# A change to a kernel

A Trainium2 kernel in raw Bass. Each change is traced through the code before it is run; then its result is given, and at the end why.

## The kernel

This version passes the check below. Parts that the changes do not touch are left out, as marked.

~~~python
import concourse.bass as bass
from concourse import mybir
from contextlib import ExitStack
def sandwich_kernel(nc, dense, adj_rows, adj_cols, adj_vals, wq, wk, wv_w, wv_b, qkv_w, wq_t, wk_t, out_w, out_b,
                    conv_pad, keys_t, w1_t, b1_t, w2_t, b2, rw_t, rb, out):
    fp32 = mybir.dt.float32
    bf16 = mybir.dt.bfloat16
    fp16 = mybir.dt.float16
    i32 = mybir.dt.int32
    ALU = mybir.AluOpType
    ACT = mybir.ActivationFunctionType
    AX = mybir.AxisListType
    P = 128
    B, N, D = dense.shape
    NT = N // P
    T = B * NT
    H, DH, L = 8, 64, 32
    LW = N // L
# ... lines 19 to 28 left out
    EG = 8
    EACT = 2
    NG = EC // EG
    QK = wq.shape[1]
    NS = 3
    E, TOPK = keys_t.shape[1], 4
    F = w1_t.shape[2]
    FC = F // P
    EPS = 1e-5
    S = 2
    TS = T // S
    JT = TS * TOPK
    NI = JT + E - 1
    JALL, IALL = S * JT, S * NI
    XW = D + 2 * E
# ... lines 44 to 52 stand in the diff
    POOL_PRE = NT + 1
    LANES_ACT = TS - 2
    ctx = ExitStack()
    with ctx:
        def sb(name, shape, dt=fp32):
            return ctx.enter_context(nc.sbuf_tensor(name, shape, dt))
        def sem(name):
            return ctx.enter_context(nc.semaphore(name))
        x = sb("x", [P, T, D])
        xn = sb("xn", [P, T, D])
        xnT = sb("xnT", [P, T * P])
        value = sb("value", [P, T, D])
# ... lines 65 to 86 left out
        ident = sb("ident", [P, P])
# ... lines 88 to 94 left out
        eps_c = sb("eps_c", [P, 2])
        of_table = sb("of_table", [P, 3])
        zeros = sb("zeros", [P, N], bf16)
# ... lines 98 to 100 left out
        stats = sb("stats", [P, T, 6])
        mv = sb("mv", [P, T, 2])
        std = sb("std", [P, T])
        rstd = sb("rstd", [P, T])
        xlT = sb("xlT", [P, B * L])
        EDGE_OC, EDGE_OR = EDGES // 2, EDGES // 2 + NT * EG * P
        WB = F + FC
        shared = sb("shared", [P, max(EDGE_OR + EG * N, E * (WB + FC * D))])
        colb = shared[:, 0:EDGE_OC].bitcast(fp16)
        oh_c = shared[:, EDGE_OC:EDGE_OR].bitcast(bf16).rearrange("p (a c n) -> p a c n", a=2, c=NT)
        oh_r = shared[:, EDGE_OR:EDGE_OR + EG * N].bitcast(bf16).rearrange("p (a j n) -> p a j n", a=2, j=EG)
# ... lines 112 to 120 left out
        BH = B // S
# ... lines 122 to 166 left out
        shift = sb("shift", [P, T])
        nmr = sb("nmr", [P, T])
# ... lines 169 to 173 left out
        logits, tmp_e, k0, k1, k2, k3, pos_e = [of_att(TE).rearrange("p (t e) -> p t e", t=TS) for _ in range(7)]
        chosen = pos_e
        after = attf[:, 0:JT * E // 2].bitcast(bf16).rearrange("p (j e) -> p j e", e=E)
# ... lines 177 to 179 left out
        pos, lane, tile_of, pos_i, lane_i = [of_att(TS * TOPK).rearrange("p (t k) -> p t k", t=TS) for _ in range(5)]
# ... lines 181 to 184 left out
        yk_0 = attf[:, 0:3 * TOPK * YW].rearrange("p (a k n) -> p a k n", a=3, k=TOPK)
        gates = attf[:, 3 * TOPK * YW:3 * TOPK * YW + TE].rearrange("p (t e) -> p t e", t=TS)
        x2n = sb("x2n", [P, T])
# ... lines 188 to 192 left out
        code = sb("code", [P, T])
        row_of = sb("row_of", [P, T])
        place = sb("place", [P, JT])
        ncode = sb("ncode", [P, T])
# ... lines 197 to 200 left out
        xd = [nc.dram_tensor(f"xd{h}", [P * TS, XW], fp32, kind="Internal").ap() for h in range(S)]
        yd = nc.dram_tensor("yd", [TOPK * P * T, D], fp32, kind="Internal").ap()
        xT_ring = xnT[:, 0:2 * N].rearrange("p (a n) -> p a n", a=2)
        xrow = xnT[:, 2 * N:2 * N + TS * XW].rearrange("p (t w) -> p t w", w=XW)
        tot, cum = [xnT[:, 7 * N + i * TE:7 * N + (i + 1) * TE].rearrange("p (e t) -> p e t", e=E) for i in range(2)]
        HOT = TOPK * P // 2
        hot_lane, hot_tile, away = [[
            m[:, a:a + n * k * w // 2].bitcast(fp16).rearrange("p (a k n) -> p a k n", a=n, k=k)
            for n, (m, a) in zip(ns, at)] for ns, k, w, at in (
                (HB, TOPK, P, ((early, 0), (xnT, 0))),
                ((TS, HB[1]), TOPK, JT, ((early, 3 * SLOTS * D // 2), (xnT, HB[1] * HOT))),
                (HB, 1, P, ((early, HB[0] * HOT), (xnT, 7 * N))))]
        khots = attf[:, 2 * TE:(2 + TOPK) * TE].rearrange("p (k t e) -> p k t e", k=TOPK, t=TS)
        khot_pos = xnT[:, 0:TOPK * TE].rearrange("p (k t e) -> p k t e", k=TOPK, t=TS)
        scaled = xnT[:, 2 * N:2 * N + TS * D].rearrange("p (t d) -> p t d", d=D)
        part_of = [early[:, 2 * N + k * TE:2 * N + (k + 1) * TE].rearrange("p (t e) -> p t e", t=TS) for k in range(TOPK)]
        xgT = early[:, 0:SLOTS * D].rearrange("p (a d) -> p a d", a=SLOTS)
        yg = early[:, SLOTS * D:2 * SLOTS * D].rearrange("p (a d) -> p a d", a=SLOTS)
        idx_src, idx_dst = [early[:, 2 * SLOTS * D + i * JALL:2 * SLOTS * D + (i + 1) * JALL].bitcast(mybir.dt.uint32)
                            for i in range(2)]
        valf = value[:, :, :].rearrange("p t d -> p (t d)")
        work = [0]
# ... lines 223 to 229 stand in the diff
        zero_r = attf[:, 3 * TOPK * YW + TE:3 * TOPK * YW + 2 * TE]
        w1_now = shared[:, 0:WR * WB].rearrange("p (a f) -> p a f", a=WR)
        w1b = nc.dram_tensor("w1b", [P, E, WB], fp32, kind="Internal").ap()
        mask = [attf[:, 3 * TOPK * YW - JT * E // 2:3 * TOPK * YW].bitcast(bf16).rearrange("p (j e) -> p j e", e=E),
                sb("mask_1", [P, JT, E], bf16)]
# ... lines 235 to 242 stand in the diff
        bank = [ctx.enter_context(nc.psum_tensor(f"bank{i}", [P, 512], fp32)) for i in range(8)]
        x_in = [sem(f"x_in{i}") for i in range(4)]
        wv_in, wqkv_in, wt_in, encw_in, band_in = [sem(s) for s in (
            "wv_in", "wqkv_in", "wt_in", "encw_in", "band_in")]
        edge_in, col_moved, ffnc_in = [sem(s) for s in ("edge_in", "col_moved", "ffnc_in")]
        w_in = sem("w_in")
        const_step, const_ready = sem("const_step"), sem("const_ready")
        dve_step, act_step = sem("dve_step"), sem("act_step")
        stat_ready, std_ready, xn_ready, xnT_ps, xnT_ready, val_ps, val_ready, xl_ready = [sem(s) for s in (
            "stat_ready", "std_ready", "xn_ready", "xnT_ps", "xnT_ready", "val_ps", "val_ready", "xl_ready")]
        xl_ps, ql_ps, ql_ready, kl_ps, kl_ready, v_ps, v_ready = [sem(s) for s in (
            "xl_ps", "ql_ps", "ql_ready", "kl_ps", "kl_ready", "v_ps", "v_ready")]
        a2_ps, row_shift, row_exp = [sem(s) for s in ("a2_ps", "row_shift", "row_exp")]
        r_ps, r1_ready, r3_ready, s3_ps, s3_max, p3_ready, p3T_ps, p3T_ready, a3v_ps, a3v_ready = [sem(s) for s in (
            "r_ps", "r1_ready", "r3_ready", "s3_ps", "s3_max", "p3_ready", "p3T_ps", "p3T_ready", "a3v_ps", "a3v_ready")]
        xnT_odd, p1_ready, p1T_ps, p1T_ready = [sem(s) for s in ("xnT_odd", "p1_ready", "p1T_ps", "p1T_ready")]
        xT_ready = sem("xT_ready")
        band_ps, band_ready = sem("band_ps"), sem("band_ready")
        xT_ps, max_ready, max_ps, ohr_act = [sem(s) for s in ("xT_ps", "max_ready", "max_ps", "ohr_act")]
        pz_ps, t_ready, pzT_ready, tz_ps, zn_ps, z_ready, zT_ready = [sem(s) for s in (
            "pz_ps", "t_ready", "pzT_ready", "tz_ps", "zn_ps", "z_ready", "zT_ready")]
        m_ps, m_ready, conv_ps, outT_ready, xg_ps, enc0_ready, enc_ready = [sem(s) for s in (
            "m_ps", "m_ready", "conv_ps", "outT_ready", "xg_ps", "enc0_ready", "enc_ready")]
        encT_k_q_ps, encT_ready, q_ready, ksp_ready = [sem(s) for s in (
            "encT_k_q_ps", "encT_ready", "q_ready", "ksp_ready")]
        colT_need, colT_ps, colT_ready = [sem(s) for s in ("colT_need", "colT_ps", "colT_ready")]
        ohc_ready, ohr_ready, kg_ps, kv_ready, kvu_ready, kvr_ready, kvs_ready, g_done = [sem(s) for s in (
            "ohc_ready", "ohr_ready", "kg_ps", "kv_ready", "kvu_ready", "kvr_ready", "kvs_ready",
            "g_done")]
        alpha_ps, arow_ready, aexp_ready = [sem(s) for s in ("alpha_ps", "arow_ready", "aexp_ready")]
        alpha_ready, gated_done, sw_ready, x2_ready, norm_ready, value_sum = [sem(s) for s in (
            "alpha_ready", "gated_done", "sw_ready", "x2_ready", "norm_ready", "value_sum")]
        comb_ready, ksq_ps, logit_ps, lshift, lexp = [sem(s) for s in (
            "comb_ready", "ksq_ps", "logit_ps", "lshift", "lexp")]
        xd_done, chosen_ready, prefix_ps, bexp_ready, bexp_ps, exp_ready = [sem(s) for s in (
            "xd_done", "chosen_ready", "prefix_ps", "bexp_ready", "bexp_ps", "exp_ready")]
        hot_ready, hot_used = sem("hot_ready"), sem("hot_used")
# ... lines 280 to 286 stand in the diff
        yk_in, pool_done = [sem(f"yk_in{i}") for i in range(3 + len(YCUTS) - 1)], sem("pool_done")
        out_ready, out_done = sem("out_ready"), sem("out_done")
        block = ctx.enter_context(nc.Block())
        def tok(t):
            return slice(t * P, (t + 1) * P)
        def loaded(b):
            return min(b, 2 + b // 4)
        def freed(eng, sem, count):
            if count > 0:
                eng.wait_ge(sem, count)
# ... lines 297 to 308 left out
        def x2T_bank(b):
            return bank[b % 2] if b < BH else bank[5]
        def bias_bank(q):
            return bank[2 + 4 * (q % 2)] if q < 4 else bank[4]
        def expert(eng, i):
            at = i // NI * P + i % NI
            _, e = nc.values_load_multi_w_load_instructions(
                exp_row[0:1, at:at + 1], engines=[eng.engine], min_val=0, max_val=E - 1,
# ... lines 317 to 322 left out
        def over_part(ap, t, h):
            return over_b(ap, t)[:, h * BH:(h + 1) * BH, :]
        def tiles(h):
            return slice(h * TS, (h + 1) * TS)
        def yk_at(h, c):
# ... lines 328 to 344 stand in the diff
            return t if t < TS else t % HB[1]
        @block.sync
        def _(sp):
            for b, e in ((0, 1), (1, 2), (2, 4), (4, B)):
                sp.dma_start(x[:, b * NT:e * NT, :],
# ... lines 350 to 370 left out
            sp.dma_start(w1b[:, :, F:WB], b1_t).then_inc(w_in, 16)
# ... lines 372 to 381 left out
            def store_rows(h):
                sp.wait_ge(xn_ready, B + (h + 1) * BH)
# ... lines 384 to 390 left out
            def first_weights(i):
                e = expert(sp, i)
                freed(sp, h_ready, i - WR + 1)
                sp.dma_start(w1_now[:, i % WR, :], w1b[:, bass.ds(e, 1), :].rearrange("p a f -> p (a f)"))\
                  .then_inc(w1_in[i % WR], 16)
            def finish(i):
                j = i - NI - 16
                if j == 0:
                    for s in range(RING):
                        sp.wait_ge(y_out[s], 16 * JT // RING)
                if 0 <= j < 3 * YCHUNKS and j % 3 == 0:
                    c = j // 3
                    freed(sp, yk_used, c - 2)
                    sp.dma_start(yk_0[:, c % 3, :, :], stored(0)[:, :, c * YW:(c + 1) * YW])\
                      .then_inc(yk_at(0, c)[0], 16)
# ... lines 406 to 418 left out
            for s in range(RING):
                sp.wait_ge(y_out[s], 16 * JALL // RING)
            for c, (t, e) in enumerate(zip(YCUTS, YCUTS[1:])):
                sp.dma_start(yk[:, :, t * D:e * D], stored(1)[:, :, t * D:e * D]).then_inc(yk_at(1, c)[0], 16)
            for b in range(BH, B):
                result(b)
            sp.wait_ge(out_done, 16 * B)
        @block.gpsimd
        def _(pool):
            steps = [0]
            def step(ins):
                steps[0] += 1
                ins.then_inc(const_step, 1)
                pool.wait_ge(const_step, steps[0])
# ... lines 433 to 474 left out
            for t in range(NT):
                if t == 0:
                    pool.wait_ge(gated_done, NT)
                elif t == 1:
                    pool.wait_ge(x2_ready, BH)
# ... lines 480 to 482 left out
                step(pool.tensor_tensor(out=xl[1][:, t, :, :], in0=xl[1][:, t, :, :], in1=over_part(xn, t, 1),
                                        op=ALU.subtract))
                step(pool.tensor_tensor(out=xl[1][:, t, :, :], in0=xl[1][:, t, :, :], in1=sg[1][:, t, :, :],
                                        op=ALU.mult))
                pool.tensor_tensor(out=over_part(xn, t, 1), in0=over_part(xn, t, 1), in1=xl[1][:, t, :, :],
                                   op=ALU.add).then_inc(pool_done, 1)
# ... lines 489 to 491 left out
            pool.sem_inc(pool_done, 1)
            pool.wait_ge(lexp, TOPK)
# ... lines 494 to 496 left out
            step(pool.tensor_tensor(out=xrow[:, :, D + E:XW], in0=part_of[1][:, :, :], in1=part_of[3][:, :, :], op=ALU.add))
# ... lines 498 to 500 left out
                .then_inc(gates_ready, 1)
            pool.tensor_tensor(out=gates[:, :, :], in0=gates[:, :, :],
                               in1=gsum[:, tiles(0)].unsqueeze(2).broadcast_to([P, TS, E]), op=ALU.mult)\
                .then_inc(gates_ready, 1)
# ... lines 505 to 515 stand in the diff
            pool.wait_ge(pool_done, POOL_PRE)
            pool.wait_ge(idx_ready, 1)
            pool.wait_ge(xd_done, 16)
            for n in range(JT):
                rows(n)
                if n >= BEHIND:
                    results(n - BEHIND)
            for m in range(JT - BEHIND, JT - BEHIND_2):
# ... lines 524 to 528 left out
                results(n - BEHIND_2)
            for n in range(JT + BEHIND_2, JT + BEHIND):
                rows(n)
            for n in range(JT + BEHIND, JALL):
                rows(n)
# ... lines 534 to 552 stand in the diff
            def step(ins):
                steps[0] += 1
                ins.then_inc(act_step, 1)
                act.wait_ge(act_step, steps[0])
            act.wait_ge(const_ready, 1)
            def table(n, function):
                act.activation(of_table[:, n:n + 1], eps_c[:, 0:1], function)
# ... lines 560 to 564 left out
            def deviation(b):
                act.wait_ge(stat_ready, b + 1)
                act.activation(std[:, b * NT:(b + 1) * NT], mv[:, b * NT:(b + 1) * NT, 1], ACT.Sqrt,
                               bias=eps_c[:, 0:1]).then_inc(std_ready, 1)
            def normalise(b, to):
                for t in range(b * NT, (b + 1) * NT):
                    ins = act.activation(to[:, t, 0:D], x[:, t, :], ACT.Identity, bias=nmr[:, t:t + 1],
                                         scale=rstd[:, t:t + 1])
# ... lines 573 to 577 left out
            for b in range(B):
                if b + 1 < B:
                    deviation(b + 1)
                act.wait_ge(norm_ready, b + 1)
                normalise(b, xn)
                if b % 2 == 1:
                    xnT_copy(b - 1)
            table(0, ACT.Exp)
# ... lines 586 to 598 left out
            for c in range(2):
                act.wait_ge(ql_ps, c + 1)
                act.activation(qlT[:, 2 * c:2 * c + 2, :].rearrange("p c n -> p (c n)"), bank[4 + c][:, :], ACT.Copy,
                               scale=DH ** -0.5 / LW).then_inc(ql_ready, 1)
# ... lines 603 to 644 left out
            act.activation(q_tok[:, :, :].rearrange("p t q -> p (t q)"), bank[2][:, 0:NT * QK], ACT.Copy,
                           scale=QK ** -0.5).then_inc(q_ready, 1)
# ... lines 647 to 652 left out
            def row_distances(pair, s, used=True):
                if used:
                    act.wait_ge(ohr_act, 4 * pair + 2 * s)
                for a in range(EACT):
                    ins = act.activation(row_away[:, a, :], iota_r[:, :], ACT.Abs, scale=-1.0,
                                         bias=idx_f[:, 0, bass.ds((2 * pair + s) * EG + EG - EACT + a, 1)])
                ins.then_inc(ohr_act, 1)
            def last_rows(pair, s):
                act.wait_ge(ohr_act, 4 * pair + 2 * s + 1)
                ins = act.activation(oh_r[:, s, EG - EACT:EG, :], row_away[:, :, :], ACT.Relu, bias=ones[:, 0:1],
                                     scale=-1.0).then_inc(ohr_act, 1)
# ... lines 664 to 697 left out
            def part_std(h, n, quarter):
                act.wait_ge(stat_ready, B + n)
                act.activation(std[:, tiles(h)], mv[:, tiles(h), 1], ACT.Sqrt, bias=eps_c[:, quarter:quarter + 1])\
                   .then_inc(std_ready, 1)
            def x2T_copy(b):
                act.wait_ge(xnT_ps, B + b + 1)
                act.activation(xT_ring[:, b % 2, :], x2T_bank(b)[:, :], ACT.Copy).then_inc(xnT_ready, 1)
            def row(t, b):
                ins = act.activation(xrow[:, t % TS, 0:D], x[:, t, :], ACT.Identity, bias=nmr[:, t:t + 1],
                                     scale=rstd[:, t:t + 1])
# ... lines 708 to 712 left out
            def hot_lanes(t):
                h, s = t // TS, t % HB[t // TS]
                freed(act, hot_used, t - HB[h] + 1)
                step(act.activation(away[h][:, s, 0, :], iota_r[:, 0:P], ACT.Abs, scale=-1.0,
                                    bias=lane[:, t % TS, TOPK - 1:TOPK]))
                act.activation(hot_lane[h][:, s, TOPK - 1, :], away[h][:, s, 0, :], ACT.Relu,
                               bias=code[:, t:t + 1], scale=ncode[:, t:t + 1]).then_inc(hot_lane_ready, 1)
# ... lines 720 to 724 left out
            def gT_copy(h):
                act.wait_ge(gT_ps, 5 * h + 1)
                act.activation(gT[:, :, :].rearrange("p q n -> p (q n)"), bank[4][:, TE:2 * TE], ACT.Copy)\
                   .then_inc(gT_ready, 1)
            def bias_copy(q):
                h = q // 4
                act.wait_ge(gT_ps, 5 * h + q % 4 + 2)
                act.activation(xn[:, q * NT:(q + 1) * NT, :].rearrange("p t d -> p (t d)"), bias_bank(q)[:, :],
                               ACT.Copy).then_inc(gT_ready, 1)
# ... lines 734 to 738 left out
            act.wait_ge(norm_ready, B + 1)
# ... lines 740 to 747 left out
            for q in range(BH):
                bias_copy(q)
            table(2, ACT.Gelu)
            def prepare(i):
                if i == 8:
                    part_std(1, 3, 1)
                elif i in (15, 17, 19, 21):
                    x2T_copy(BH + (i - 15) // 2)
                elif i == 22:
                    part_std(1, 4, 0)
                elif 25 <= i < 25 + TS:
                    t = TS + i - 25
                    if t == TS:
                        act.wait_ge(norm_ready, B + 2)
# ... lines 762 to 769 left out
            def finish(i):
# ... lines 771 to 775 left out
                elif j == 46:
                    part_std(0, 5, 0)
                elif 49 <= j < 49 + TS:
                    t = j - 49
                    if t == 0:
                        act.wait_ge(norm_ready, B + 3)
                    last_norm(t)
            def gelu(i):
                act.wait_ge(up_ps, i + 1)
                freed(act, down_ps, i - 1)
                for c in range(FC):
                    ins = act.activation(hT[:, i % 2, tok(c)], bank[2 + i % 2][:, tok(c)], ACT.Gelu,
                                         bias=w1_now[:, i % WR, F + c:F + c + 1])
# ... lines 789 to 794 left out
            def last_norm(t):
                ins = act.activation(xn[:, t, :], xn[:, t, :], ACT.Identity, bias=nmr[:, t:t + 1],
                                     scale=rstd[:, t:t + 1])
                if t % NT == NT - 1:
                    ins.then_inc(value_sum, 1)
# ... lines 800 to 802 left out
            for i in range(IALL):
                gelu(i)
                for n in range(brought(i), brought(i + 1)):
                    xT_copy(n)
                if i < NI:
# ... lines 808 to 817 stand in the diff
            v = nc.vector
            def step(ins):
                steps[0] += 1
                ins.then_inc(dve_step, 1)
                dve.wait_ge(dve_step, steps[0])
            def row_stats(src, t, last):
                for i in t:
                    ins = v.bn_stats(stats[:, i, :], src[:, i, :])
                step(ins)
                for i in t:
                    ins = v.bn_aggr(mv[:, i, :], stats[:, i, :])
                ins.then_inc(last, 1)
            def batch(b):
                return range(b * NT, (b + 1) * NT)
            def norm(sl):
                step(v.reciprocal(rstd[:, sl], std[:, sl]))
                return v.scalar_tensor_tensor(out=nmr[:, sl], in0=mv[:, sl, 0], scalar=-1.0, in1=rstd[:, sl],
                                              op0=ALU.mult, op1=ALU.mult)
            def batch_norm(b):
                dve.wait_ge(std_ready, b + 1)
                norm(slice(b * NT, (b + 1) * NT)).then_inc(norm_ready, 1)
            def values(b):
                if b == 0:
                    dve.wait_ge(wv_in, 32)
                dve.wait_ge(val_ps, b + 1)
# ... lines 843 to 847 left out
            step(v.tensor_reduce(out=ident_c[:, :], in_=ident[:, :].rearrange("p (h j) -> p j h", j=L), axis=AX.X,
# ... lines 849 to 853 left out
            def stats_of(b):
                dve.wait_ge(x_in[loaded(b)], 16)
                row_stats(x, batch(b), stat_ready)
# ... lines 857 to 883 left out
            v.tensor_copy(xlT[:, :], bank[7][:, 0:B * L]).then_inc(xl_ready, 1)
# ... lines 885 to 891 left out
            def shift_max(ps, dst, mx, out_sem):
                step(v.tensor_reduce(out=mx, in_=ps, axis=AX.X, op=ALU.max))
                v.tensor_tensor(out=dst, in0=ps, in1=mx.unsqueeze(2).broadcast_to(list(dst.shape)),
                                op=ALU.subtract).then_inc(out_sem, 1)
# ... lines 896 to 929 left out
            def p1_max(h):
                dve.wait_ge(a2_ps, h + 2)
                sl = slice(h * 16, (h + 1) * 16)
                step(v.tensor_reduce(out=p1m[:, sl], in_=bank[6 + h][:, :].rearrange("p (a j) -> p a j", j=L),
                                     axis=AX.X, op=ALU.max))
            def p1_shift(h):
                sl = slice(h * 16, (h + 1) * 16)
# ... lines 937 to 1020 left out
            def enc(b):
                some = xn[:, b * NT:(b + 1) * NT, :]
# ... lines 1023 to 1057 left out
            def lower(pair, s):
                dve.wait_ge(kvu_ready, 2 * (2 * pair + s) + 2)
                v.tensor_tensor(out=kvs[:, s, :, 2, :], in0=kvr[:, s, :, :], in1=kvs[:, s, :, 1, :],
                                op=ALU.subtract).then_inc(kvs_ready, 1)
# ... lines 1062 to 1069 left out
            dve.sem_inc(kv_ready, 2)
# ... lines 1071 to 1088 left out
            enc(BH + 3).then_inc(enc_ready, 1)
# ... lines 1090 to 1110 left out
            def some_stats(src, t0, t1, last):
                for t in range(t0, t1):
                    ins = v.bn_stats(stats[:, t, :], src[:, t, :])
                step(ins)
                for t in range(t0, t1):
                    ins = v.bn_aggr(mv[:, t, :], stats[:, t, :])
                if last:
                    ins.then_inc(stat_ready, 1)
            def norm_1(h):
                sl = tiles(h)
                dve.wait_ge(std_ready, B + 2 * h + 1)
                step(v.reciprocal(rstd[:, sl], std[:, sl]))
            def shifts(h):
                sl = tiles(h)
                step(v.tensor_tensor(out=shift[:, sl], in0=mv[:, sl, 0], in1=rstd[:, sl], op=ALU.mult))
            def second_x_of(t0, t1):
                some = slice(t0, t1)
                step(v.tensor_tensor(out=scaled[:, some, :], in0=xn[:, some, :],
                                     in1=rstd[:, some].unsqueeze(2).broadcast_to([P, t1 - t0, D]), op=ALU.mult))
                v.tensor_tensor(out=x[:, some, :], in0=x[:, some, :], in1=scaled[:, some, :], op=ALU.add)\
                 .then_inc(x2_ready, (t1 - t0) // NT)
            def second_x(t0, t1):
# ... lines 1133 to 1137 left out
                if t1 % NT == 0:
                    dve.wait_ge(x2_ready, t1 // NT)
                else:
                    step(ins)
            def norm_2(h):
                dve.wait_ge(std_ready, B + 2 * h + 2)
                norm(tiles(h)).then_inc(norm_ready, 1)
                dve.wait_ge(norm_ready, B + h + 1)
# ... lines 1146 to 1155 left out
            def square_norm(h):
                sl = tiles(h)
# ... lines 1158 to 1166 left out
            def lowered():
                v.tensor_tensor(out=gates[:, :, :], in0=logits[:, :, :], in1=top8[:, :, 0:1].broadcast_to([P, TS, E]),
                                op=ALU.subtract).then_inc(lshift, 1)
# ... lines 1170 to 1214 left out
            def gates_1(h):
                sl = tiles(h)
                if h == 1:
                    dve.wait_ge(lexp, TOPK + 1)
                    step(v.tensor_tensor(out=gates[:, :, :], in0=gates[:, :, :], in1=chosen_b[:, :, :], op=ALU.mult))
                else:
                    dve.wait_ge(pool_done, POOL_PRE)
                step(v.tensor_reduce(out=gsum[:, sl], in_=gates[:, :, :], axis=AX.X, op=ALU.add))
                v.reciprocal(gsum[:, sl], gsum[:, sl]).then_inc(sorted_ready, 1)
# ... lines 1224 to 1248 left out
            def tile_hots(t0, n):
                h, s = t0 // TS, hot_slot(t0)
                v.tensor_tensor(out=hot_tile[h][:, s:s + n, :, :].rearrange("p a k n -> p (a k) n"),
                                in0=iota_r[:, 0:JT].unsqueeze(1).broadcast_to([P, n * TOPK, JT]),
                                in1=tile_of[:, t0 % TS:t0 % TS + n, :].rearrange("p t k -> p (t k)").unsqueeze(2)
                                .broadcast_to([P, n * TOPK, JT]), op=ALU.is_equal).then_inc(hot_ready, 1)
# ... lines 1255 to 1278 left out
            dve.wait_ge(x2_ready, BH)
# ... lines 1280 to 1285 left out
            dve.sem_inc(gated_done, 1)
# ... lines 1287 to 1375 left out
            def finish(i):
                j = i - NI - 18
                if 0 <= j < 3 * YCHUNKS:
                    c = j // 3
                    two = xn[:, 2 * c:2 * c + 2, :]
                    if j % 3 < 2:
                        dve.wait_ge(*yk_at(0, c))
                        if c == 0 and j == 0:
                            dve.wait_ge(gT_ready, 5)
                        for k in (2 * (j % 3), 2 * (j % 3) + 1):
                            ins = v.tensor_tensor(out=two, in0=two, in1=yk_0[:, c % 3, k, :]
                                                  .rearrange("p (t d) -> p t d", d=D), op=ALU.add)
                            if k < TOPK - 1:
# ... lines 1389 to 1392 left out
                    else:
                        some_stats(xn, 2 * c, 2 * c + 2, c == YCHUNKS - 1)
                elif j == 30:
                    norm_3(0)
                elif j >= 30 and (j - 36) % 4 == 0 and 0 <= (j - 36) // 4 < BH:
                    add_up((j - 36) // 4)
            def norm_3(h):
                sl = tiles(h)
                dve.wait_ge(std_ready, B + 5 + h)
                step(norm(sl))
                v.tensor_tensor(out=nmr[:, sl], in0=nmr[:, sl], in1=shift[:, sl], op=ALU.subtract)\
                 .then_inc(norm_ready, 1)
# ... lines 1405 to 1414 stand in the diff
                n, h = g * GRP, g * GRP // JT
                s, r, j = n % SLOTS, n % XR, n % JT
                dve.wait_ge(xgT_ps, n + GRP)
                v.tensor_tensor(out=own[:, s:s + GRP, :].rearrange("p j (a e) -> p j a e", a=2),
                                in0=xg[:, r:r + GRP, D:XW].rearrange("p j (a e) -> p j a e", a=2),
                                in1=mask[h][:, j:j + GRP, :].unsqueeze(2).broadcast_to([P, GRP, 2, E]),
                                op=ALU.mult).then_inc(own_ready, 1)
                if n >= SLOTS:
                    for m in range(n, n + GRP):
                        dve.wait_ge(y_out[m % RING], 16 * ((m - SLOTS) // RING + 1))
# ... lines 1425 to 1428 left out
            def y_add(i, e):
                at = slot_of(i, e)
# ... lines 1431 to 1433 left out
                y = yg[:, bass.ds(at, 1), :].rearrange("p a d -> p (a d)")
                v.scalar_tensor_tensor(out=y, in0=bank[6 + i % 2][:, 0:P],
                                       scalar=own_f[:, bass.ds(at * (2 * E) + e, 1)],
# ... lines 1437 to 1441 left out
            for i in range(IALL):
# ... lines 1443 to 1448 left out
                    y_add(i - 2, e)
                if i < NI:
                    prepare(i)
                else:
# ... lines 1453 to 1478 stand in the diff
            def transposes(dst, src, n, width=P):
# ... lines 1480 to 1488 stand in the diff
                if c < 2:
                    pe.wait_ge(val_ready, B - 1 + c)
                else:
                    pe.wait_ge(band_ready, 1)
                mm(bank[2 + c % 2][:, 0:w], flip[:, :], band_up[:, :, :].rearrange("p h m -> p (h m)")[:, c * N:c * N + w],
                   start=True, stop=True).then_inc(band_ps, 1)
            def value_product(b):
# ... lines 1496 to 1500 left out
                for t in range(NT):
                    ins = mm(bank[2 + b % 2][:, tok(t)], xnT[:, tok(b * NT + t)], wv_sb[:, :], start=True, stop=True)
                ins.then_inc(val_ps, 1)
            for b in range(B):
# ... lines 1505 to 1507 left out
                transposes(lambda t: bank[b % 2][:, tok(t)], lambda t: xn[:, b * NT + t, :], NT).then_inc(xnT_ps, 1)
                for t in range(NT):
                    at = b * L + t * (P // LW)
                    ins = mm(bank[7][:, at:at + P // LW], xn[:, b * NT + t, :], blk_l[:, :], start=True, stop=True)
                if b == B - 1:
# ... lines 1513 to 1515 left out
            def v_product(t):
# ... lines 1517 to 1520 left out
                mm(bank[3 - t % 2][:, :], xnT[:, tok(t)], wqkv_sb[:, 2 * H * DH:3 * H * DH], start=True, stop=True)\
# ... lines 1522 to 1524 left out
            for c in range(HP):
                ins = mm(bank[4 + c // 2][:, (c % 2) * B * L:(c % 2 + 1) * B * L], wqkv_sb[:, c * P:(c + 1) * P], xlT[:, :],
# ... lines 1527 to 1529 left out
            for c in range(HP):
                ins = mm(bank[6 + c // 2][:, (c % 2) * B * L:(c % 2 + 1) * B * L],
# ... lines 1532 to 1534 left out
            value_product(B - 2)
            pe.wait_ge(colT_need, 1)
            pe.wait_ge(*xnT_of(B - 1))
            nc.tensor.transpose(bank[1][:, 0:P], idx_f[:, 1, :], ident[:, :]).then_inc(colT_ps, 1)
            def head(ap, h, cols=slice(None)):
# ... lines 1540 to 1542 left out
            pe.wait_ge(*xnT_of(B - 2))
            for b in range(B):
                lm = slice(b * L, (b + 1) * L)
                for h in range(H):
                    col = (b * G2 + h // HG) * L
                    ins = mm(bank[0][(h % HG) * L:(h % HG + 1) * L, col:col + L], head(qlT, h, lm), head(klT, h, lm),
# ... lines 1549 to 1564 left out
            for g in range(G2):
                mm(bank[6 + g][:, :], r3[:, g * P:(g + 1) * P], xnT[:, 0:N], start=True, stop=True).then_inc(s3_ps, 1)
# ... lines 1567 to 1598 left out
            def p3_T(g):
                pe.wait_ge(outT_ready, g + 1)
                transposes(lambda t: bank[4 + g][:, tok(t)], lambda t: p3[:, g, tok(t)], NT).then_inc(p3T_ps, 1)
# ... lines 1602 to 1682 left out
            for h in range(H):
                g, q = h // HG, slice(h % HG * L, (h % HG + 1) * L)
                ins = mm(bank[5 - h // 2 % 2 * 3][h % 2 * DH:(h % 2 + 1) * DH, g * L:(g + 1) * L], a3v[q, g, :],
# ... lines 1686 to 1688 left out
            for h in range(H):
                g, q = h // HG, slice(h % HG * L, (h % HG + 1) * L)
                ins = mm(bank[7 * (1 - g)][q, 0:D], head(mT, h), head(outw_sb, h), start=True, stop=True)
# ... lines 1692 to 1694 left out
            for t in range(NT):
                for g in range(G2):
                    ins = mm(bank[6][:, tok(t)], p1T[:, g, tok(t)], mw[:, g, :], start=False, stop=(g == G2 - 1),
# ... lines 1698 to 1700 left out
            transposes(lambda t: bank[1][:, tok(t)], lambda t: xn[:, t, :], NT).then_inc(encT_k_q_ps, 1)
            pe.wait_ge(encT_ready, 1)
            for t in range(NT):
                ins = mm(bank[3][:, t * QK:(t + 1) * QK], encT[:, tok(t)], wk_sb[:, :], start=True, stop=True)
            ins.then_inc(encT_k_q_ps, 1)
            for t in range(NT):
                ins = mm(bank[2][:, t * QK:(t + 1) * QK], encT[:, tok(t)], wq_sb[:, :], start=True, stop=True)
            ins.then_inc(encT_k_q_ps, 1)
            pe.sem_inc(kg_ps, 2)
            pe.sem_inc(g_done, 2)
            pe.wait_ge(ksp_ready, 1)
            mm(bank[4][:, 0:NT * NS * QK], zeros[:, 0:P], zeros[:, 0:NT * NS * QK], start=True, stop=False,
               skip_group_check=True)
            def gather(pair, s):
                pe.wait_ge(ohc_ready, 2 * pair + s + 1)
                pe.wait_ge(kv_ready, 2 * pair + s + 1)
                for j in range(EG):
                    for c in range(NT):
                        for n in range(NS):
                            ins = mm(bank[s][:, j * QK:(j + 1) * QK], oh_c[:, s, c, j * P:(j + 1) * P],
                                     ksp[:, c, n, :], start=(c == 0 and n == 0), stop=(c == NT - 1 and n == NS - 1))
                ins.then_inc(kg_ps, 1)
            def segment(pair, s):
# ... lines 1724 to 1726 left out
                for j in range(EG):
                    for c in range(NT):
                        ins = mm(bank[4][:, c * NS * QK:(c + 1) * NS * QK], oh_r[:, s, j, tok(c)],
# ... lines 1730 to 1735 left out
                segment(pair, 0)
                gather(pair + 1, 0)
                segment(pair, 1)
            gather(NG // 2 - 1, 1)
            segment(NG // 2 - 1, 0)
# ... lines 1741 to 1750 stand in the diff
            ins.then_inc(alpha_ps, 1)
            pe.wait_ge(comb_ready, 1)
            mm(bank[5][:, 0:E], ones[:, :], ksq[:, :], start=True, stop=True)
            mm(bank[5][:, E:2 * E], ones[:, :], comb[:, :], start=True, stop=True).then_inc(ksq_ps, 1)
            def x2_T(b):
                pe.wait_ge(x2_ready, b + 1)
                if b > BH:
                    pe.wait_ge(xnT_ready, B // 2 + b)
                transposes(lambda t: x2T_bank(b)[:, tok(t)], lambda t: x[:, b * NT + t, :], NT).then_inc(xnT_ps, 1)
            def router(b):
                if b == 0:
                    pe.wait_ge(comb_ready, 2)
                pe.wait_ge(xnT_ready, B // 2 + b + 1)
                for t in range(NT):
                    at = (b % BH * NT + t) * E
                    ins = mm(bank[4][:, at:at + E], xT_ring[:, b % 2, tok(t)], comb[:, :], start=True, stop=True)
                if b % BH == BH - 1:
                    ins.then_inc(logit_ps, 1)
            def prefix(h):
                pe.wait_ge(chosen_ready, h + 1)
                flat = chosen_b[:, :, :].rearrange("p t e -> p (t e)")
                mm(bank[5][:, 0:TE], upper[:, :], flat, start=True, stop=True).then_inc(prefix_ps, 1)
                mm(bank[5][:, TE:2 * TE], ones_b[:, :], flat, start=True, stop=True).then_inc(prefix_ps, 1)
            def table(t):
                h, s = t // TS, t % HB[t // TS]
                if act_lane(t):
                    pe.wait_ge(hot_lane_ready, act_lanes(t))
                pe.wait_ge(hot_ready, t + 1 + t // NT + 1 if h == 0 else TS + TS // NT + 2 * (t - TS + 1))
                for k in range(TOPK):
                    ins = mm(bank[5][:, 0:JT], hot_lane[h][:, s, k, :], hot_tile[h][:, hot_slot(t), k, :],
                             start=(t % TS == 0 and k == 0), stop=(t % TS == TS - 1 and k == TOPK - 1))
                ins.then_inc(hot_used, 1)
            def step_experts(h):
                pe.wait_ge(bexp_ready, h + 1)
                mm(bank[7 - 3 * h][0:1, 0:P], blk_exp[:, 0:1], ident[:, :], start=True, stop=True).then_inc(bexp_ps, 1)
            def gates_T(h):
                pe.wait_ge(gates_ready, 2 * h + 2)
                transposes(lambda q: bank[4][:, TE + q * P:TE + (q + 1) * P],
                           lambda q: gates[:, q * BT:(q + 1) * BT, :].rearrange("p t e -> p (t e)"), TS // BT)\
                    .then_inc(gT_ps, 1)
            def bias_rows(q):
# ... lines 1792 to 1797 stand in the diff
                    router(b - 1)
            router(BH - 1)
            pe.wait_ge(const_ready, 3)
            prefix(0)
            for t in range(TS):
                table(t)
            step_experts(0)
            gates_T(0)
            for q in range(BH):
                bias_rows(q)
            def prepare(i):
                if i in (14, 16, 18, 20):
                    b = BH + (i - 14) // 2
                    x2_T(b)
                    if b > BH:
                        router(b - 1)
                elif i == 22:
                    router(B - 1)
# ... lines 1816 to 1819 left out
                if hots_of(i - 1):
                    table(hots_of(i - 1))
            def finish(i):
                j = i - NI
                if j == 1:
                    gates_T(1)
# ... lines 1826 to 1832 stand in the diff
                pe.wait_ge(xgT_ready, tile_at(i) + 1)
                pe.wait_ge(w1_in[i % WR], 16 * (i // WR + 1))
                freed(pe, h_ready, i - 1)
                x_now = xgT[:, bass.ds(slot_of(i, e), 1), :].rearrange("p a d -> p (a d)")
                for c in range(FC):
                    ins = mm(bank[2 + i % 2][:, tok(c)], w1_now[:, i % WR, tok(c)], x_now, start=True, stop=True)
                ins.then_inc(up_ps, 1)
            def down(i, e):
                pe.wait_ge(h_ready, i + 1)
                freed(pe, y_ready, i - 1)
                for c in range(FC):
                    ins = mm(bank[6 + i % 2][:, 0:D], hT[:, i % 2, tok(c)], w2_sb[:, bass.ds(e, 1), c, :]
# ... lines 1845 to 1850 left out
            pe.wait_ge(gT_ready, 5)
            before, e, after_e = None, None, expert(pe, 0)
            for i in range(IALL):
# ... lines 1854 to 1860 left out
                    rows_T(n)
                if i >= 1:
                    down(i - 1, before)
                if i < NI:
                    prepare(i)
# ... lines 1866 to 1871 stand in the diff
    from concourse.bass_utils import run_bass_kernel_spmd
    a = {k.split("_", 2)[2]: np.asarray(v) for k, v in inputs.items()}
    E, F, D = a["w1"].shape
    P, DH = 128, 64
    H = a["qkv_w"].shape[1] // (3 * DH)
    taps = a["conv_w"].reshape(H, -1)
    K = taps.shape[1]
    conv_pad = np.zeros((H, 2 * P - 2 + K), taps.dtype)
# ... lines 1880 to 1882 left out
    arrays = dict(
# ... lines 1884 to 1886 left out
        keys_t=a["keys"].T, w1_t=a["w1"].transpose(2, 0, 1), b1_t=a["b1"].reshape(E, F // P, P).transpose(2, 0, 1),
        w2_t=a["w2"].reshape(E, D, F // P, P).transpose(3, 0, 2, 1), b2=a["b2"], rw_t=a["rw"].T, rb=a["rb"])
# ... lines 1889 to 1896 left out
~~~

## The check

Each version is built for the chip and then run in the instruction-level simulator with its race detector on. The run must end, and the outputs must be finite and agree with the reference within bounds. A version can fail by a data race, a semaphore race, a deadlock, NaN or inf, wrong values, a read of memory that it has not written, or a refusal by the build. The simulator fills memory that was never written with NaN and refuses most reads of bytes that still belong to an earlier tile. The race detector takes semaphore waits and drains, with what follows from them, as order. Queue order serves between TensorE's matmuls and transposes, except in the row-tile case below; on another engine it does not order a compute instruction's write after an earlier compute instruction's read, whatever the distance. It also counts as data races, when nothing orders them, two engines on one PSUM bank and 32-partition quadrant, reads included; two matmuls from different row tiles of one tiling mode into one bank and quadrant; and two Pool instructions in which different Q7 cores both read or both write the same 16 partitions, the cores being counted from each operand's start partition. A wait on an engine's compute instruction covers its earlier compute instructions. Most reads of SBUF or PSUM bytes last written under another tensor's name are refused, padding included.

## Change 1, to the kernel above

~~~diff
--- before.py
+++ after.py
@@ -44,9 +44,10 @@
     RING = 8
     SLOTS = 32
     LEAD = 3
-    BEHIND = 28
+    BEHIND = 36
     GRP = 4
-    XR = 12
+    XR = 24
+    XSEM = 12
     WR = 4
     BEHIND_2 = 13
     HB = [4, 2]
@@ -223,7 +224,7 @@
         def of_work(width):
             work[0] += width
             return valf[:, work[0] - width:work[0]]
-        xg = of_work(XR * XW).rearrange("p (a d) -> p a d", a=XR)
+        xg = shared[:, WR * WB:WR * WB + XR * XW].rearrange("p (a d) -> p a d", a=XR)
         hT = of_work(2 * F).rearrange("p (a f) -> p a f", a=2)
         own_f = of_work(SLOTS * 2 * E)
         own = own_f.rearrange("p (a n) -> p a n", a=SLOTS)
@@ -235,8 +236,8 @@
         gT = pinv_c[:, 2 * WB + JALL:2 * WB + JALL + TE].rearrange("p (q n) -> p q n", n=P)
         YCHUNKS = TS * D // YW
         yk = shared[:, 0:TOPK * TS * D].rearrange("p (k n) -> p k n", k=TOPK)
-        YCUTS = [0, 2, 4, 8, TS]
-        YPOOL = 4
+        YCUTS = [b * NT for b in range(BH + 1)]
+        Y_PE = (1, 3)
         khot = [k0, k1, k2, k3]
         topf = idx_f[:, 0, :].rearrange("p (t k) -> p t k", t=T)
         gsum = p1m
@@ -280,7 +281,7 @@
         sorted_ready, hot_lane_ready, idx_ready = [sem(s) for s in ("sorted_ready", "hot_lane_ready", "idx_ready")]
         gates_ready, yk_used = sem("gates_ready"), sem("yk_used")
         gT_ps, gT_ready, own_ready = sem("gT_ps"), sem("gT_ready"), sem("own_ready")
-        xg_in, y_out = [[sem(f"{s}{i}") for i in range(n)] for s, n in (("xg_in", XR), ("y_out", RING))]
+        xg_in, y_out = [[sem(f"{s}{i}") for i in range(n)] for s, n in (("xg_in", XSEM), ("y_out", RING))]
         xgT_ps, xgT_ready, up_ps, h_ready, down_ps, y_ready = [sem(s) for s in (
             "xgT_ps", "xgT_ready", "up_ps", "h_ready", "down_ps", "y_ready")]
         w1_in = [sem(f"w1_in{s}") for s in range(WR)]
@@ -328,17 +329,15 @@
             return (yk_in[c % 3], 16 * (c // 3 + 1)) if h == 0 else (yk_in[3 + c], 16)
         def stored(h):
             return yd.rearrange("(k s p t) d -> s p k (t d)", k=TOPK, s=S, p=P)[h, :, :, :]
-        def of_vector(c):
-            n = YCUTS[c + 1] - YCUTS[c]
-            return YCUTS[c], YCUTS[c + 1] - n // YPOOL
-        def of_pool(c):
-            return of_vector(c)[1], YCUTS[c + 1]
         def act_lane(t):
             return t < LANES_ACT or t >= TS
         def act_lanes(t):
             return t + 1 if t < LANES_ACT else LANES_ACT + max(0, t + 1 - TS)
         def of_pair(r, o):
             return r.rearrange("p (c o l) -> p c o l", o=2, l=L)[:, :, o, :]
+        def last_sum(t):
+            c = t // NT - BH
+            return bank[Y_PE.index(c)][:, tok(t % NT)] if c in Y_PE else xn[:, t, :]
         def xnT_of(b):
             return (xnT_odd if b % 2 else xnT_ready, b // 2 + 1)
         def hot_slot(t):
@@ -505,11 +504,15 @@
             def rows(n):
                 if n >= XR:
                     pool.wait_ge(own_ready, 3 * ((n - XR) // GRP) + 1)
+                if n >= XSEM:
+                    pool.wait_ge(xg_in[n % XSEM], 16 * (n // XSEM))
                 pool.indirect_dma_start(out=xg[:, n % XR, :], out_offset=None, in_=xd[n // JT][:, :],
                                         in_offset=bass.IndirectOffsetOnAxis(ap=idx_src[:, n:n + 1], axis=0))\
-                    .then_inc(xg_in[n % XR], 16)
+                    .then_inc(xg_in[n % XSEM], 16)
             def results(m):
                 pool.wait_ge(y_ready, step_of(m) + E)
+                if m >= RING:
+                    pool.wait_ge(y_out[m % RING], 16 * (m // RING))
                 pool.indirect_dma_start(out=yd[:, :],
                                         out_offset=bass.IndirectOffsetOnAxis(ap=idx_dst[:, m:m + 1], axis=0),
                                         in_=yg[:, m % SLOTS, :], in_offset=None).then_inc(y_out[m % RING], 16)
@@ -534,19 +537,6 @@
                 results(n - BEHIND)
             for m in range(JALL - BEHIND, JALL):
                 results(m)
-            for c in range(len(YCUTS) - 1):
-                t0, t1 = of_pool(c)
-                if t0 == t1:
-                    pool.sem_inc(pool_done, 1)
-                    continue
-                pool.wait_ge(*yk_at(1, c))
-                for k in range(TOPK):
-                    ins = pool.tensor_tensor(out=xn[:, TS + t0:TS + t1, :], in0=xn[:, TS + t0:TS + t1, :],
-                                             in1=yk[:, k, t0 * D:t1 * D].rearrange("p (t d) -> p t d", d=D),
-                                             op=ALU.add)
-                    if k < TOPK - 1:
-                        step(ins)
-                ins.then_inc(pool_done, 1)
         @block.scalar
         def _(act):
             steps = [0]
@@ -808,10 +798,20 @@
                     prepare(i)
                 else:
                     finish(i)
-            part_std(1, 6, 0)
-            act.wait_ge(norm_ready, B + 4)
-            for t in range((BH + 1) * NT, T):
-                last_norm(t)
+            def last_std(c):
+                act.wait_ge(stat_ready, B + 6 + c)
+                act.activation(std[:, (BH + c) * NT:(BH + c + 1) * NT], mv[:, (BH + c) * NT:(BH + c + 1) * NT, 1],
+                               ACT.Sqrt, bias=eps_c[:, 0:1]).then_inc(std_ready, 1)
+            def last_norms(c):
+                act.wait_ge(norm_ready, B + 4 + c)
+                for t in range((BH + c) * NT if c < BH - 1 else T - NT // 2, (BH + c + 1) * NT):
+                    ins = act.activation(xn[:, t, :], last_sum(t), ACT.Identity, bias=nmr[:, t:t + 1],
+                                         scale=rstd[:, t:t + 1])
+                ins.then_inc(value_sum, 1)
+            table(1, ACT.Sqrt)
+            for c in range(BH):
+                last_std(c)
+                last_norms(c)
         @block.vector
         def _(dve):
             steps = [0]
@@ -1405,10 +1405,7 @@
                 dve.wait_ge(norm_ready, B + 3 + h)
             def add_up(b):
                 sl = slice(b * NT, (b + 1) * NT)
-                if b < BH:
-                    dve.wait_ge(value_sum, b + 1)
-                elif b > BH:
-                    dve.wait_ge(value_sum, b)
+                dve.wait_ge(value_sum, b + 1)
                 v.tensor_tensor(out=x[:, sl, :], in0=x[:, sl, :], in1=xn[:, sl, :], op=ALU.add)\
                  .then_inc(out_ready, 1)
             def bring(g):
@@ -1453,26 +1450,45 @@
                     finish(i)
             for i in (IALL - 2, IALL - 1):
                 y_add(i, expert(dve, i))
-            def cut_stats(c):
-                dve.wait_ge(pool_done, POOL_PRE + c + 1)
-                some_stats(xn, TS + YCUTS[c], TS + YCUTS[c + 1], c == CUTS - 1)
-            CUTS = len(YCUTS) - 1
-            dve.wait_ge(gT_ready, 10)
-            for c in range(CUTS):
+            def last_adds(c, t0, t1):
                 dve.wait_ge(*yk_at(1, c))
-                t0, t1 = of_vector(c)
                 for k in range(TOPK):
                     step(v.tensor_tensor(out=xn[:, TS + t0:TS + t1, :], in0=xn[:, TS + t0:TS + t1, :],
                                          in1=yk[:, k, t0 * D:t1 * D].rearrange("p (t d) -> p t d", d=D), op=ALU.add))
-                if c >= 1:
-                    cut_stats(c - 1)
-            cut_stats(CUTS - 1)
-            norm_3(1)
-            for t in batch(BH):
-                ins = v.tensor_scalar(xn[:, t, :], xn[:, t, :], rstd[:, t:t + 1], nmr[:, t:t + 1], ALU.mult, ALU.add)
+            def last_stats(c):
+                for t in batch(BH + c):
+                    ins = v.bn_stats(stats[:, t, :], last_sum(t))
+                step(ins)
+                for t in batch(BH + c):
+                    ins = v.bn_aggr(mv[:, t, :], stats[:, t, :])
+                ins.then_inc(stat_ready, 1)
+            def last_shift(c):
+                sl = slice((BH + c) * NT, (BH + c + 1) * NT)
+                dve.wait_ge(std_ready, B + 6 + c)
+                step(norm(sl))
+                v.tensor_tensor(out=nmr[:, sl], in0=nmr[:, sl], in1=shift[:, sl], op=ALU.subtract)\
+                 .then_inc(norm_ready, 1)
+            dve.wait_ge(gT_ready, 10)
+            last_adds(0, 0, NT)
+            last_stats(0)
+            last_adds(2, 2 * NT, 3 * NT)
+            last_shift(0)
+            dve.wait_ge(val_ps, B + 1)
+            last_stats(1)
+            last_stats(2)
+            last_shift(1)
+            add_up(BH)
+            last_shift(2)
+            dve.wait_ge(val_ps, B + 2)
+            last_stats(3)
+            add_up(BH + 1)
+            last_shift(3)
+            dve.wait_ge(norm_ready, B + 4 + 3)
+            for t in range(T - NT, T - NT // 2):
+                ins = v.tensor_scalar(xn[:, t, :], last_sum(t), rstd[:, t:t + 1], nmr[:, t:t + 1], ALU.mult, ALU.add)
             step(ins)
-            for b in range(BH, B):
-                add_up(b)
+            add_up(BH + 2)
+            add_up(BH + 3)
         @block.tensor
         def _(pe):
             mm = nc.tensor.matmul
@@ -1480,9 +1496,10 @@
                 for t in range(n):
                     ins = nc.tensor.transpose(dst(t), src(t), ident[:, :])
                 return ins
+            def idle(n, at):
+                for _ in range(n):
+                    mm(bank[at][:, :], zeros[:, 0:P], zeros[:, :], start=True, stop=True)
             pe.wait_ge(const_ready, 1)
-            for _ in range(13):
-                mm(bank[6][:, :], zeros[:, 0:P], zeros[:, :], start=True, stop=True)
             def band_product(c):
                 w = BAND_CUTS[c]
                 pe.wait_ge(band_in, 16)
@@ -1741,10 +1758,12 @@
             segment(NG // 2 - 1, 1)
             mm(bank[4][:, 0:NT * NS * QK], zeros[:, 0:P], zeros[:, 0:NT * NS * QK], start=False, stop=True,
                skip_group_check=True).then_inc(alpha_ps, 1)
+            idle(3, 7)
             pe.wait_ge(arow_ready, 1)
             for t in range(NT):
                 ins = mm(bank[5][0:1, tok(t)], araw[:, t:t + 1], ident[:, :], start=True, stop=True)
             ins.then_inc(alpha_ps, 1)
+            idle(6, 7)
             pe.wait_ge(arow_ready, 3)
             for t in range(NT):
                 ins = mm(bank[6][:, t:t + 1], arow[0:1, tok(t)], ones[0:1, 0:1], start=True, stop=True)
@@ -1792,6 +1811,8 @@
                 pe.wait_ge(gT_ready, max(q, 1) if q < 4 else q + 2)
                 mm(bias_bank(q)[:, :], gT[:, q % 4 // 2, :], b2_bd[:, (q % 2) * 512:(q % 2 + 1) * 512],
                    start=True, stop=True).then_inc(gT_ps, 1)
+            pe.wait_ge(stat_ready, B + 1)
+            idle(10, 7)
             for b in range(BH):
                 x2_T(b)
                 if b >= 1:
@@ -1826,7 +1847,7 @@
                 elif j in (4, 6, 8, 10):
                     bias_rows(4 + (j - 4) // 2)
             def rows_T(n):
-                pe.wait_ge(xg_in[n % XR], 16 * (n // XR + 1))
+                pe.wait_ge(xg_in[n % XSEM], 16 * (n // XSEM + 1))
                 freed(pe, xgT_ready, n - 1)
                 nc.tensor.transpose(bank[n % 2][:, 0:P], xg[:, n % XR, 0:D], ident[:, :]).then_inc(xgT_ps, 1)
             def up(i, e):
@@ -1866,6 +1887,21 @@
                 else:
                     finish(i)
             down(IALL - 1, e)
+            def last_sums(c):
+                some = bank[Y_PE.index(c)][:, :]
+                mm(some, ident[:, :], xn[:, (BH + c) * NT:(BH + c + 1) * NT, :].rearrange("p t d -> p (t d)"),
+                   start=True, stop=False)
+                pe.wait_ge(*yk_at(1, c))
+                for k in range(TOPK):
+                    ins = mm(some, ident[:, :], yk[:, k, c * NT * D:(c + 1) * NT * D], start=False,
+                             stop=(k == TOPK - 1))
+                ins.then_inc(val_ps, 1)
+            idle(34, 2)
+            pe.wait_ge(*yk_at(1, 0))
+            idle(8, 2)
+            pe.wait_ge(gT_ready, 10)
+            for c in Y_PE:
+                last_sums(c)
 def kernel(**inputs):
     import numpy as np
     import concourse.bacc as bacc
~~~

### Trace

1. The diff, hunk by hunk.
 - Constants: BEHIND 28→36, XR 12→24, new XSEM=12.
 - `xg` moves from `valf` to `shared[:, WR*WB:...]`; `hT` and `own_f` slide down in `valf`.
 - YCUTS becomes one cut per batch; YPOOL goes; `Y_PE=(1,3)`.
 - `xg_in` has XSEM semaphores.
 - `of_vector`/`of_pool` go; `last_sum` picks bank 0 or 1, or `xn`.
 - Pool: `rows` and `results` get waits on `xg_in` and `y_out`; Pool's tail sums are removed.
 - ACT tail: `last_std`, `last_norms` per batch.
 - `add_up` waits `value_sum` b+1 for every b.
 - DVE tail: `last_adds`, `last_stats`, `last_shift`, half of the final normalise.
 - PE: warm-up on bank 6 removed; `idle` on banks 7 and 2; `rows_T` uses XSEM; `last_sums` into banks 0 and 1.

2. Sizes. A bank of 512 columns holds NT tiles of 128, so NT=4, N=512. B=8 follows from BH=B//2 and the eight `bias_rows` (q under 4 and 4 to 7), so T=32, TS=16, JT=64, JALL=128. `gT` takes two 128-column pieces from `bank[4][:, TE:2*TE]`, so TE=256, E=16, XW=160, NI=79, IALL=158. YCUTS=[0,4,8,12,16] still has five entries, so `yk_in` keeps seven semaphores.

3. New place of `xg`: 24*160=3840 floats after the four w1 slots. `yk` covers `shared[:, 0:8192]`. Can the final `yk` load overwrite `xg` while it is read? SP waits `y_out[s], 16 * JALL // RING` on all eight rings. Each result DMA followed Pool's wait on `y_ready`, DVE increments that after its earlier `own` products, and those waited `xgT_ps, n + GRP`. Both readers are covered. The first write into `xg` follows `pool.wait_ge(xd_done, 16)`, long after the one-hot views of `shared` were consumed. The placement of `w2_sb` and the value of F are left out, so an overlap there is not judged.

4. `xg_in` sharing. rows(12) waits `xg_in[0]` ≥16, so rows(0) has landed; rows(24) waits ≥32; rows(127) waits `xg_in[7]` ≥160. PE waits 16*(n//12+1): 16 for n=0, 32 for n=12, 176 for n=127. One DMA is in flight per semaphore, which the Trainium skill's DMA page asks for, since partial increments of two DMAs could otherwise fill a count. Slot reuse: rows(24) waits `own_ready` 1, i.e. group 0; that group also waited for its four transposes. Closed. `results(m)` similarly waits 16*(m//8) on its ring.

5. Can BEHIND=36 with SLOTS=32 deadlock? bring(8), n=32..35, waits for results(0..3). Those are issued after rows(36..39), which need groups 3 only (n-24=12..15), brought long before. results(0) needs y_ready step_of(0)+16, whose tiles plus the lead lie under 36. Middle: results(28..50) follow rows(63); the unchanged BEHIND_2 section follows; its left-out lines are not guessed. rows(77..99) need groups up to (99-24)//4=18, n=72..75, whose slots wait for results(40..43), already issued. Last: bring(31) needs results(92..95), which follow rows(127), which needs group 25 (n=100..103), which waits for results(68..71), issued at rows(104..107). No cycle in the printed order.

6. Removed warm-up and `idle`. Nothing waits on the removed matmuls. The idle matmuls at the alpha stage write bank 7; the printed neighbours use banks 4, 5, 6. Its printed last earlier use is the `mw` product, consumed before enc. idle(10,7) precedes `step_experts(0)` into bank 7 on the same queue. `pe.wait_ge(stat_ready, B + 1)` is met by statistics that x2_ready itself needs, so it adds no dependency. idle(34,2) follows `down(IALL-1)`, whose `h_ready` wait of 158 covers ACT's gelu reads of bank 2.

7. Semaphore counts in the tail. Before it, part_std runs n=1..5, so `stat_ready` and `std_ready` stand at B+5. `last_stats(0)` gives B+6, and `last_std(c)` waits B+6+c; `last_stats` is called in order 0,1,2,3. `last_std` gives `std_ready` B+6+c, matching `last_shift`. `norm_ready` stands at B+3 and `last_shift(c)` brings it to B+4+c, matching `last_norms`. `value_sum` is 4 after the first half; `last_norms` adds one each, and `add_up(BH+c)` waits 5+c. `val_ps` is B after the value products, then B+1, B+2. All agree.

8. `last_sums`: bank 0 for c=1, bank 1 for c=3, five matmuls of 512 fp32 columns each, start on the first. `gT_ready` 10 covers the bias rows in `xn`; `yk_at(1, c)` covers `yk`. ACT overwrites those `xn` tiles only after `norm_ready`, which follows `val_ps`, so PE's reads are done. Values are the intended sums.

9. PSUM neighbours for c=1: DVE's `last_stats(1)` reads bank 0 after val_ps B+1, while PE works on bank 1. ACT's `last_norms(1)` reads bank 0 after `norm_ready` B+5, which DVE raises after those statistics. DVE does not read bank 0 again. Closed by that wait.

10. PSUM neighbours for c=3. `last_sum(t)` for t=28..31 gives c=3, `Y_PE.index(3)`=1, so all four tiles lie in bank 1, partitions 0 to 127. ACT's `last_norms(3)` takes `range(T - NT // 2, ...)`, t=30 and 31, after `act.wait_ge(norm_ready, B + 4 + c)` = B+7. DVE takes t=28 and 29 with `v.tensor_scalar(xn[:, t, :], last_sum(t), ...)` after `dve.wait_ge(norm_ready, B + 4 + 3)`, the same B+7. Does anything order the two sides? DVE's next wait on ACT is `value_sum` 7 in `add_up(BH + 2)`, after its two reads, and 7 is raised by ACT's batch 2. ACT waits on nothing DVE raises after B+7. Different columns do not help: the Trainium skill's PSUM page says ScalarE and VectorE on one bank and quadrant collide even when both read and the columns are disjoint. In the replaced code both engines read `xn` in SBUF here, so the hazard is new.

11. Remaining places: `table(1, ACT.Sqrt)` writes a scratch column. `tensor_scalar` has one PSUM tensor input and [P,1] scalars, legal on VectorE. The final `add_up(BH+3)` waits value_sum 8 and `step(ins)` covers DVE's own half.

12. Weighing: counts, slot reuse and progress hold. The fault is step 10: ACT and DVE both read bank 1, all quadrants, released by the same semaphore value with no order between them. It exists on every schedule, independent of data. The forecast is a data race, a PSUM bank conflict in the final normalise.

Verdict before the run: it fails with a data race (chance of passing: 4 in 100).

### Result

The version failed with a data race.

~~~text
PsumBankConflict: PSUM bank conflict (core 0): Activation READ(bank1) and the earlier DVE READ(bank1) both use PSUM bank 1, partitions 0-31, and nothing orders them: the earlier instruction is DVE instruction #1223 and engine Activation is only synchronized with DVE instructions through #1221.
Prior Instruction I-11242 : DVE TensorScalarPtr out=[dt.float32@xn_set+3712:[[4096, 128], [1, 128]]] in=[dt.float32@bank1_set+128:[[512, 128], [1, 128]], dt.float32@rstd_set+29:[[32, 128], [1, 1]], dt.float32@nmr_set+29:[[32, 128], [1, 1]]] op0=AluOpType.mult reverse0=False op1=AluOpType.add reverse1=False apply_transpose=False is_tensor_scalar_addr=False is_scalar_tensor_tensor=False is_tensor_tensor_scan=False negate_second_output=False  update:S[dve_step]++1
Current Instruction I-4726 : ACT Activation wait:S[norm_ready]>=15 out=[dt.float32@xn_set+3840:[[4096, 128], [1, 128]]] in=[dt.float32@bank1_set+256:[[512, 128], [1, 128]], dt.float32@nmr_set+30:[[32, 128], [1, 1]], dt.float32@rstd_set+30:[[32, 128], [1, 1]], 0] func=ActivationFunctionType.Identity 
~~~

## Trying a fix

Step 10 found this fault: DVE #1223 is the `tensor_scalar` on tile 29, the Activation is `last_norms(3)` on tile 30, both in bank 1 after `norm_ready` 15. Separate banks for the two halves cure it and keep both engines at work, unlike a wait.

~~~diff
--- before.py
+++ after.py
@@ -338,5 +338,5 @@
         def last_sum(t):
             c = t // NT - BH
-            return bank[Y_PE.index(c)][:, tok(t % NT)] if c in Y_PE else xn[:, t, :]
+            return bank[Y_PE.index(c) + t % NT // (NT // 2) * 2][:, tok(t % NT)] if c in Y_PE else xn[:, t, :]
         def xnT_of(b):
             return (xnT_odd if b % 2 else xnT_ready, b // 2 + 1)
@@ -1889,11 +1889,13 @@
             down(IALL - 1, e)
             def last_sums(c):
-                some = bank[Y_PE.index(c)][:, :]
-                mm(some, ident[:, :], xn[:, (BH + c) * NT:(BH + c + 1) * NT, :].rearrange("p t d -> p (t d)"),
-                   start=True, stop=False)
-                pe.wait_ge(*yk_at(1, c))
-                for k in range(TOPK):
-                    ins = mm(some, ident[:, :], yk[:, k, c * NT * D:(c + 1) * NT * D], start=False,
-                             stop=(k == TOPK - 1))
+                for s in range(2):
+                    t0, t1 = c * NT + s * NT // 2, c * NT + (s + 1) * NT // 2
+                    some = bank[Y_PE.index(c) + 2 * s][:, s * N // 2:(s + 1) * N // 2]
+                    mm(some, ident[:, :], xn[:, TS + t0:TS + t1, :].rearrange("p t d -> p (t d)"),
+                       start=True, stop=False)
+                    pe.wait_ge(*yk_at(1, c))
+                    for k in range(TOPK):
+                        ins = mm(some, ident[:, :], yk[:, k, t0 * D:t1 * D], start=False,
+                                 stop=(k == TOPK - 1))
                 ins.then_inc(val_ps, 1)
             idle(34, 2)
~~~

DVE now normalises tiles 28 and 29 from bank 1 and ACT tiles 30 and 31 from bank 3, so their unordered reads share no bank. Banks 2 and 3 were last read by the gelus, which `down` covers through `h_ready` 158; the idle matmuls are in TensorE's own queue. `val_ps` still rises once per batch, after both halves. The risk is a left-out use of these banks or a later fault hidden by this one. Chance of passing: 86 in 100.

The patched version passed the check.

The run confirms that separate banks clear the report and that the check finds no second fault behind it. The patch cures the fault: tiles 28 and 29 stay in bank 1, tiles 30 and 31 go to bank 3, and both engines still work unordered. It also splits batch 1 over banks 0 and 2, which the fault did not ask for; splitting batch 3 alone was the smaller place. The patched version was not run on a chip.

## Why change 1 failed

The rule that decides the case comes from the message and from the Trainium skill's PSUM page: ScalarE and VectorE on one bank and quadrant conflict, reads and disjoint columns included. Before the change both engines read `xn` in SBUF here, where no such rule binds them. A chip is exposed too: that page reports PSUM_COLLISION and wrong data for overlapping reads of this kind. This kernel on a chip: not run.

The trace in hindsight. The forecast was right, and step 10 decided it. The recount agrees on 160 and 176 in step 4, on groups 18 and 25 in step 5, and on the tail counts in step 7. Step 3's remark that the one-hot views were consumed, step 6's on the consumption of bank 7, and step 7's starting count for `part_std` n=1 and 2 rested partly on left-out lines. The patched version keeps the new `xg` place, the XSEM scheme and the idle matmuls and passes, so those doubts are settled for the check.

To carry over. When a change moves an operand from SBUF into PSUM, list every engine that reads or writes that bank, and look for an order between each two of them; two engines released by the same semaphore value have none from it. Two engines need separate banks or quadrants, or an order, even if both only read different columns.
